# Transformer block: two attention layers, dense and capacity-routed expert feed-forward layers

A Trainium2 kernel in raw Bass, and a series of changes to it. Each change is traced through the code, then its result is given.

The kernel takes B = 16 tiles of 128 by 128 through attention to a context, a gated expert layer, a second attention with extra context rows, and a routed expert layer. PE does the matmuls and transposes into eight PSUM banks, ACT does exponentials and copies out of PSUM, DVE does reductions and residuals, and Pool builds masks, powers and products. Each of these engines runs its own software-pipelined loop in which `body(b)` works on several neighbouring tiles at once, in buffers indexed by the tile modulo 2 to 5. Counting semaphores, one per kind of step, order producers and consumers and also guard the reuse of banks and slots. Phases are separated by `engines_meet`, where the engines drain and wait for `phase_end`.

## The inputs

The reference program's inputs, by name, type and shape:

~~~text
x: float32 [16, 128, 128]
ctx_768: float32 [16, 128, 96]
L0_xattn_wq: float32 [128, 128]
L0_xattn_bq: float32 [128]
L0_xattn_wk: float32 [96, 128]
L0_xattn_bk: float32 [128]
L0_xattn_wv: float32 [96, 128]
L0_xattn_bv: float32 [128]
L0_xattn_wo: float32 [128, 128]
L0_xattn_bo: float32 [128]
L0_ffn_gate_w: float32 [8, 128]
L0_ffn_We: float32 [8, 128, 128]
L1_xattn_Wq: float32 [128, 1024]
L1_xattn_Wk: float32 [96, 1024]
L1_xattn_Wv: float32 [96, 1024]
L1_xattn_Wo: float32 [1024, 128]
L1_xattn_bo: float32 [128]
L1_xattn_q_down: float32 [128, 32]
L1_xattn_q_up: float32 [32, 1024]
L1_xattn_q_alpha: float32 [1]
L1_xattn_k_down: float32 [96, 32]
L1_xattn_k_up: float32 [32, 1024]
L1_xattn_k_alpha: float32 [1]
L1_xattn_v_down: float32 [96, 32]
L1_xattn_v_up: float32 [32, 1024]
L1_xattn_v_alpha: float32 [1]
L1_xattn_o_down: float32 [1024, 32]
L1_xattn_o_up: float32 [32, 128]
L1_xattn_o_alpha: float32 [1]
L1_xattn_Wk_ipa: float32 [96, 1024]
L1_xattn_Wv_ipa: float32 [96, 1024]
L1_ffn_router_w1: float32 [128, 128]
L1_ffn_router_w2: float32 [128, 16]
L1_ffn_w1: float32 [16, 128, 256]
L1_ffn_w2: float32 [16, 128, 256]
L1_ffn_w3: float32 [16, 256, 128]
~~~

## The kernel

This version passes the check below. Parts that the changes do not touch are left out, as marked.

~~~python
from contextlib import ExitStack
import concourse.bass as bass
from concourse import mybir
F32 = mybir.dt.float32
BF16 = mybir.dt.bfloat16
I32 = mybir.dt.int32
ALU = mybir.AluOpType
ACT = mybir.ActivationFunctionType
X = mybir.AxisListType.X
B, S, D = 16, 128, 128
C = 96
H = 16
D0 = D // H
D1 = 64
ID = H * D1
RANK = 32
IPA = 4
ORG = S - IPA
E0 = 8
E1, F1 = 16, 256
EG = E1 // 4
CAP = 32
EPS = 1e-5
CH = 4
NCH = H // CH
BANK = 512
def named(make, prefix, names):
    return type(prefix, (), {name: make(f"{prefix}_{name}") for name in names.split()})
def after(eng, sem, value):
    if not isinstance(value, int) or value >= 1:
        eng.wait_ge(sem, value)
def there(b):
    return not isinstance(b, int) or 0 <= b < B
def there_expert(e):
    return not isinstance(e, int) or e < E1
# ... lines 36 to 45 left out
def build_program(nc, T, out):
    with ExitStack() as ctx:
        def sb(name, shape, dt=F32):
            return ctx.enter_context(nc.sbuf_tensor(name, shape, dt))
        def sem(name):
            return ctx.enter_context(nc.semaphore(name))
        banks = ctx.enter_context(nc.psum_tensor("bank", [128, 8, BANK], F32))
# ... lines 53 to 55 left out
        MAXB = bank[0]
        SCB = bank[1:3]
        OB = bank[3:5]
        PB = bank[5:7]
        TB = bank[7]
        def tile_rows(i):
            return slice(32 * i, 32 * i + 32)
        def blocks(b_, rows=128):
            return b_[0:rows, :].rearrange("p (g n) -> p g n", g=CH)
# ... lines 65 to 77 left out
            def again(self):
                self.at = 0
            def take(self, shape, dt=F32):
                rows, dims = shape[0], shape[1:]
                n = 1
                for d in dims:
                    n *= d
                words = n if dt in (F32, I32) else n // 2
                assert self.at + words <= self.size, (self.at + words, self.size)
                flat = self.tile[0:rows, self.at:self.at + words]
                self.at += words
                if dt != F32:
                    flat = flat.bitcast(dt)
                letters = "abcde"[:len(dims)]
                return flat.rearrange(f"p ({' '.join(letters)}) -> p {' '.join(letters)}",
                                      **dict(zip(letters, dims)))
# ... lines 94 to 104 left out
        p0T = early.take([128, 2, CH, CH, 128])
        vm0 = early.take([128, 5, CH, 128])
        km0 = early.take([128, 3, CH, 128], BF16)
        early.take([128, 1024])
        attn0_slots = early.at
        k0T = sb("k0T", [128, 4, 128])
        v0T = sb("v0T", [128, 2, 128])
        q0T = sb("q0T", [128, 2, 128])
        q0_bf = sb("q0_bf", [128, 3, 128], BF16)
        xn_in = sb("xn_in", [128, 3, D])
        negmax0 = sb("negmax0", [128, 2, 128], BF16)
        negmax0T = sb("negmax0T", [128, 2, 128], BF16)
        rsum0 = sb("rsum0", [128, 2, 128])
# ... lines 118 to 215 left out
        ipa_v_dram = nc.dram_tensor("ipa_v_scratch", (B, 2 * IPA, 8, D), F32, kind="Internal").ap()
        block = ctx.enter_context(nc.Block())
        made = named(sem, "made", "ext consts ident hmask masks cols bias_w bias_p bias ones")
        got = named(sem, "got", "x0 x ctx0 ctx attn0 ffn0 attn1 ipa route stored")
        ln = named(sem, "ln", "stats mv veps rstd")
        phase_end = sem("phase_end")
        A = named(sem, "a", "ctx_tr cT xn xb tr xT qkv q_sb q_bf k_sb v_sb vm km qm smax maxed negT negT_sb "
                            "score exp pv rsum o proj x_new stats")
        F = named(sem, "f", "gate_tr gateT lower xn tr xT logit step ex slot y ys0 ys1 ysum x_new stats")
        W = named(sem, "w", "turned downT alpha zeros made taken out back")
        Z = named(sem, "z", "xn tr xT q q_sb k0 k1 k0_sb k1_sb v v_sb score maxed sub exp sum rsum norm turned p_sb o o_sb "
                            "proj x_new stats ipa_score ipa_step ipa_sub ipa_exp ipa_p ipa_turn ipa_pT")
        R = named(sem, "r", "wide count xn tr xT hid h logit step ex turned slot")
        G = named(sem, "g", "xn row turned oh got xg")
        X1 = named(sem, "x", "w0 w1 w2 w3 gv silu h eo eo_act eo_dve")
        w_in = (X1.w0, X1.w1, X1.w2, X1.w3)
        Y = named(sem, "y", "sum x_new stored")
# ... lines 233 to 235 left out
        FOLDS = 16
        def fold_bank(s):
            return OB[s] if s < 2 else bank[(6, 7, 0, 5)[(s - 2) % 4]]
        def engines_meet(eng, n):
            eng.drain().then_inc(phase_end, 1)
            eng.wait_ge(phase_end, 5 * n)
        def dve_xn(dve, Z, b, u):
            dve.tensor_scalar(xn[:, u, :], x_all[:, b, :], mv[:, b, 0:1], rstd[:, b, :],
                              ALU.subtract, ALU.mult).then_inc(Z.xn, 1)
        def dve_residual(dve, Z, t, add):
            dve.tensor_tensor(x_all[:, t, :], add, x_all[:, t, :], ALU.add).then_inc(Z.x_new, 1)
            dve.wait_ge(Z.x_new, t + 1)
        def dve_stats(dve, Z, t):
            dve.bn_stats(stats[:, t, :], x_all[:, t, :]).then_inc(Z.stats, 1)
# ... lines 250 to 324 left out
        def _(pool):
# ... lines 326 to 333 left out
            for base, way in ((0, 1), (D0 - 1, -1)):
                pool.wait_ge(made.hmask, 1 if way == 1 else 2)
                pool.affine_select(out=hmask[:, :], in_=hmask[:, :], compare_op=ALU.is_ge, fill=0.0, base=base,
                                   pattern=[[-D0 * way, H]], channel_multiplier=way).then_inc(made.hmask, 1)
            pool.tensor_copy(ext[:, :, :], ident[:, 0:C].unsqueeze(1).broadcast_to((128, 2, C))).then_inc(made.ext, 1)
            def rstds(n, first, end):
                pool.wait_ge(ln.veps, 2 * n - 1 if first == 0 else 2 * n)
                pool.tensor_tensor(rstd[:, first:end, 0], veps[:, first:end], minus_half[:, first:end], ALU.pow)\
                    .then_inc(ln.rstd, 1)
            for g in range(CH):
                cols = own_col[:, g, :].rearrange("p (i c) -> p i c", i=4)
                pool.memset(cols, 0.0).then_inc(made.cols, 1)
                pool.wait_ge(made.cols, 2 * g + 1)
                pool.memset(cols[:, :, D0 * g:D0 * g + D0], 1.0).then_inc(made.cols, 1)
            rstds(1, 0, 4)
            pool.memset(negmax0[:, :, :], 0.0).then_inc(made.consts, 1)
            wide0 = (128, CH, 128)
            own_rows = own_row[:, :].unsqueeze(2).broadcast_to(wide0)
            pool.wait_ge(made.masks, 1)
            pool.wait_ge(made.bias, 1)
            pool.wait_ge(made.cols, 2 * CH)
            def body(b):
                a, c = b + 4, b + 3
                if b == -3:
                    rstds(1, 4, B)
                if there(a):
                    pool.wait_ge(A.xn, a + 1)
                    pool.tensor_tensor(x_all[:, a, :], x_all[:, a, :], bias0[:, :], ALU.add).then_inc(A.xb, 1)
                if there(c):
                    pool.wait_ge(A.k_sb, c + 1)
                    after(pool, A.smax, 2 * (c - 2))
                    pool.tensor_tensor(km0[:, c % 3, :, :], k0T[:, c % 4, :].unsqueeze(1).broadcast_to(wide0), own_rows,
                                       ALU.mult).then_inc(A.km, 1)
                    pool.wait_ge(A.q_sb, c + 1)
                    after(pool, A.score, 2 * (c - 3))
                    pool.tensor_tensor(qm0[:, c % 4, :, :], q0T[:, c % 2, :].unsqueeze(1).broadcast_to(wide0), own_rows,
                                       ALU.mult).then_inc(A.qm, 1)
                    pool.wait_ge(A.v_sb, c + 1)
                    after(pool, A.pv, c - 4)
                    pool.tensor_tensor(vm0[:, c % 5, :, :], v0T[:, c % 2, :].unsqueeze(1).broadcast_to(wide0), own_col[:, :, :],
                                       ALU.mult).then_inc(A.vm, 1)
            for b in range(-4, B):
                body(b)
            rstds(2, 0, B - 2)
            rstds(2, B - 2, B)
            engines_meet(pool, 1)
            pool.memset(ipa_kT, 0.0).then_inc(W.zeros, 1)
# ... lines 381 to 390 left out
            for b in range(B):
                for n in range(CH):
                    pool.wait_ge(Z.rsum, CH * b + n + 1)
                    part = p1[:, b % 2, n, :, :]
                    pool.tensor_tensor(part, part, rsum1[:, b % 2, CH * n:CH * n + CH].unsqueeze(2).broadcast_to((128, CH, ORG)),
                                       ALU.mult).then_inc(Z.norm, 1)
            pool.memset(rw2_wide[:, :], 0.0).then_inc(R.wide, 1)
            pool.iota(count_i[:, :], [[1, 128]], base=0, channel_multiplier=0).then_inc(R.count, 1)
# ... lines 399 to 407 left out
            def body(b, u):
                pool.wait_ge(R.tr, 4)
                after(pool, G.got, b - 1)
                pool.tensor_copy(xn[:, u, :], xn_all[:, b, :]).then_inc(G.xn, 1)
# ... lines 412 to 419 left out
        def _(dve):
# ... lines 421 to 427 left out
            def first_statistics(first, end, loaded):
                dve.wait_ge(loaded, 16)
                for b in range(first, end):
                    dve_stats(dve, ln, b)
                variances(ln.stats, 1, first, end)
# ... lines 433 to 439 left out
            dve.wait_ge(made.masks, 2)
            dve.tensor_copy(pick0[:, :, :], first_row[:, :].unsqueeze(2).broadcast_to((128, CH, 128))).then_inc(made.masks, 1)
            def xn0_of(b):
                dve.tensor_scalar(xn_in[:, b % 3, :], x_all[:, b, :], mv[:, b, 0:1], rstd[:, b, :],
                                  ALU.subtract, ALU.mult).then_inc(A.xn, 1)
            dve.wait_ge(ln.rstd, 1)
            xn0_of(0)
            dve.wait_ge(got.attn0, 16 * 8)
            dve.tensor_copy(bv0_wide[:, :], bv0[:, :].broadcast_to((128, 128))).then_inc(made.bias_w, 1)
            dve.wait_ge(made.bias_p, 1)
            dve.tensor_tensor(bias0[:, :], OUT0[:, 0:D], bias0[:, :], ALU.add).then_inc(made.bias, 1)
            dve.wait_ge(made.consts, 2)
            def normalize(to, first, end, rstds_done, done):
                dve.wait_ge(ln.rstd, rstds_done)
                for b in range(first, end):
                    dve.tensor_scalar(to[:, b, :], x_all[:, b, :], mv[:, b, 0:1], rstd[:, b, :],
                                      ALU.subtract, ALU.mult).then_inc(done, 1)
            def maxima(m, pair):
                dve.wait_ge(A.smax, 2 * m + pair + 1)
                after(dve, A.negT, m - 1)
                to = negmax0[:, m % 2, :].rearrange("p (i r) -> p i r", i=4)[:, 2 * pair:2 * pair + 2, 0:CH]
                dve.tensor_reduce(to, MAX0.rearrange("p i (g n) -> p i g n", g=CH), X, ALU.max, negate=True)\
                    .then_inc(A.maxed, 1)
            def body(b):
                n, m, t, y = b + 1, b + 2, b - 1, b - 2
                if b == -3:
                    first_statistics(4, B, got.x)
                if there(m):
                    maxima(m, 0)
                if there(n):
                    dve.wait_ge(A.negT, n + 1)
                if there(y):
                    dve.wait_ge(A.proj, y + 1)
                    dve.wait_ge(A.xb, y + 1)
                    dve.tensor_tensor(x_all[:, y, :], OUT0[:, 384:512], x_all[:, y, :], ALU.add).then_inc(A.x_new, 1)
                if there(n):
                    dve.tensor_copy(negmax0T[:, n % 2, :], OUT0[:, 256:384]).then_inc(A.negT_sb, 1)
                if there(m):
                    maxima(m, 1)
                if there(y):
                    dve.wait_ge(A.x_new, y + 1)
                    dve_stats(dve, A, y)
                if b == -3:
                    dve.wait_ge(ln.rstd, 2)
                if there(b + 5):
                    xn0_of(b + 5)
                if there(t):
                    dve.wait_ge(A.pv, t + 1)
                    dve.reciprocal(rsum0[:, t % 2, :], OUT0[:, 128:256]).then_inc(A.rsum, 1)
                    dve.wait_ge(A.rsum, t + 1)
                    dve.tensor_tensor(o0T[:, t % 2, :], OUT0[:, 0:128], rsum0[:, t % 2, :], ALU.mult).then_inc(A.o, 1)
            for b in range(-4, B + 2):
                if b == B:
# ... lines 493 to 501 left out
            steps = 0
            def step(ins):
                nonlocal steps
                steps += 1
                ins.then_inc(F.step, 1)
                dve.wait_ge(F.step, steps)
            each, pairs = (128, B, E0), (128, B, E0, E0)
# ... lines 509 to 525 left out
            def body(b, u):
                t, half = b - 1, E0 // 2
                if there(b):
                    dve.wait_ge(F.y, b + 1)
                    dve.tensor_tensor(ys[:, u, half:E0, :], blocks((SCB, OB)[u][1]),
                                      ffn_w[:, b, half:E0].unsqueeze(2).broadcast_to((128, half, D)), ALU.mult)\
                        .then_inc(F.ys1, 1)
                if there(t):
                    dve.wait_ge(F.ysum, t + 1)
                    dve_residual(dve, F, t, ysum[:, 1 - u, :])
                if there(b):
                    dve.wait_ge(F.ys1, b + 1)
                    dve.wait_ge(F.ys0, 4 * b + 4)
                    dve.tensor_reduce(ysum[:, u, :], ys[:, u, :, :].rearrange("p e d -> p d e"), X, ALU.add)\
                        .then_inc(F.ysum, 1)
                if there(t):
                    dve_stats(dve, F, t)
# ... lines 543 to 552 left out
            engines_meet(dve, 2)
            dve.wait_ge(ln.rstd, 6)
            def xn1_of(b):
                dve_xn(dve, Z, b, b % 2)
            def shifted(b, n):
                got_s = bank[n][:, 0:CH * ORG].rearrange("p (c n) -> p c n", c=CH)
                dve.wait_ge(Z.score, CH * b + n + 1)
                dve.tensor_reduce(negmax1[:, b % 2, CH * n:CH * n + CH], got_s, X, ALU.max, negate=True).then_inc(Z.maxed, 1)
            def turned(t, n):
                dve.wait_ge(Z.turned, CH * t + n + 1)
                dve.tensor_copy(p1T[:, CH * n:CH * n + CH, :], blocks(bank[(4, 6, 5, 4)[n]], ORG)).then_inc(Z.p_sb, 1)
            def summed(b, n):
                dve.wait_ge(Z.exp, CH * b + n + 1)
                part = slice(CH * n, CH * n + CH)
                dve.tensor_reduce(sums1[:, b % 2, part], p1[:, b % 2, n, :, :], X, ALU.add).then_inc(Z.sum, 1)
                dve.wait_ge(Z.sum, CH * b + n + 1)
                dve.reciprocal(rsum1[:, b % 2, part], sums1[:, b % 2, part]).then_inc(Z.rsum, 1)
            def ipa_scores(f):
                dve.wait_ge(Z.ipa_score, f + 1)
                sc = bank[7][:, 0:H * IPA].rearrange("p (h j) -> p h j", h=H)
                dve.tensor_reduce(ipa_max[:, f % 2, :], sc, X, ALU.max).then_inc(Z.ipa_step, 1)
                dve.wait_ge(Z.ipa_step, f * 3 + 1)
                dve.tensor_tensor(ipa_s[:, f % 2, :, :], sc, ipa_max[:, f % 2, :].unsqueeze(2).broadcast_to((128, H, IPA)),
                                  ALU.subtract).then_inc(Z.ipa_sub, 1)
            def ipa_norm(f):
                dve.wait_ge(Z.ipa_exp, f + 1)
                dve.tensor_reduce(ipa_sum[:, f % 2, :], ipa_s[:, f % 2, :, :], X, ALU.add).then_inc(Z.ipa_step, 1)
                dve.wait_ge(Z.ipa_step, f * 3 + 2)
                dve.reciprocal(ipa_sum[:, f % 2, :], ipa_sum[:, f % 2, :]).then_inc(Z.ipa_step, 1)
                dve.wait_ge(Z.ipa_step, f * 3 + 3)
                dve.tensor_tensor(ipa_s[:, f % 2, :, :], ipa_s[:, f % 2, :, :],
                                  ipa_sum[:, f % 2, :].unsqueeze(2).broadcast_to((128, H, IPA)), ALU.mult)\
                    .then_inc(Z.ipa_p, 1)
            def body(b):
                f, t = b + 1, b - 1
                if there(b):
                    shifted(b, 0)
                if there(t):
                    turned(t, 0)
                if there(f):
                    ipa_scores(f)
                if there(b):
                    shifted(b, 1)
                if there(t):
                    turned(t, 1)
                if there(b):
                    summed(b, 0)
                    shifted(b, 2)
                if there(t):
                    turned(t, 2)
                if there(f):
                    ipa_norm(f)
                if there(b):
                    shifted(b, 3)
                if there(f):
                    dve.wait_ge(Z.k0, f + 1)
                    dve.tensor_copy(k1T[:, f % 2, 0:4, :], bank[6][:, 0:4 * ORG].rearrange("p (c n) -> p c n", c=4))\
                        .then_inc(Z.k0_sb, 1)
                if there(t):
                    turned(t, 3)
                if there(b):
                    summed(b, 1)
                    summed(b, 2)
                if there(f):
                    dve.wait_ge(Z.ipa_turn, f + 1)
                    dve.tensor_copy(ipa_pT[0:H * IPA, f % 3, :], bank[7][0:H * IPA, 0:128]).then_inc(Z.ipa_pT, 1)
                if there(b):
                    summed(b, 3)
                if there(t):
                    dve.wait_ge(Z.proj, t + 1)
                    dve_residual(dve, Z, t, bank[7][:, 0:D])
                    dve_stats(dve, Z, t)
                if there(b + 3):
                    xn1_of(b + 3)
# ... lines 627 to 689 left out
            def body(b, u):
                after(dve, G.turned, b - 1)
                for g in range(EG):
                    ins = dve.tensor_scalar(oh_bf[:, u, g, :], count[:, :], slot_at[:, b, g:g + 1], None, ALU.is_equal)
                ins.then_inc(G.row, 1)
# ... lines 695 to 705 left out
            def body(e, g, q):
                if there_expert(e + 1):
                    gated(e + 1, g, q + 1)
                for k in range(EG):
                    dve.tensor_scalar(ohw[:, e, k, :], count[:, :], slot_at[:, e, k:k + 1],
                                      slot_w[:, e, k:k + 1], ALU.is_equal, ALU.mult)
                dve.wait_ge(X1.eo, e + 1)
                for n in range(4):
                    ins = dve.tensor_copy(eo_rows(g, q, 1, n), eo_got(q, 1, n))
                ins.then_inc(X1.eo_dve, 1)
# ... lines 716 to 718 left out
            with dve.Fori(0, B // 2) as i:
                for u in range(2):
                    b = i * 2 + u
                    dve.wait_ge(Y.sum, b + 1)
                    dve.tensor_tensor(x_all[:, b, :], bank[u][:, 0:D], x_all[:, b, :], ALU.add).then_inc(Y.x_new, 1)
        @block.scalar
        def _(act):
            act.preload_act_table(ACT.Exp)
            act.wait_ge(got.attn0, 16 * 8)
            def body(b):
                a, c, n = b + 4, b + 3, b + 4
                if n < 4:
                    act.wait_ge(A.ctx_tr, n + 1)
                    act.activation(cT_all[:, 4 * n:4 * n + 4, :], blocks(SC0[:, n, :], C), ACT.Copy).then_inc(A.cT, 1)
                if there(c):
                    act.wait_ge(A.qkv, c + 1)
                if there(a):
                    act.wait_ge(A.tr, a + 1)
                    act.activation(xT[:, a % 2, :], TURN0[:, 0:128], ACT.Copy).then_inc(A.xT, 1)
                if there(c):
                    act.activation(k0T[:, c % 4, :], TURN0[:, 256:384], ACT.Identity, bias=bk0[:, :]).then_inc(A.k_sb, 1)
                    after(act, A.qm, c - 1)
                    act.activation(q0T[:, c % 2, :], TURN0[:, 128:256], ACT.Identity, bias=bq0[:, :]).then_inc(A.q_sb, 1)
                    act.activation(q0_bf[:, c % 3, :], TURN0[:, 128:256], ACT.Identity, bias=bq0[:, :]).then_inc(A.q_bf, 1)
                    after(act, A.vm, c - 1)
                    act.activation(v0T[:, c % 2, :], TURN0[:, 384:512], ACT.Copy).then_inc(A.v_sb, 1)
                if there(b):
                    after(act, A.pv, b - 1)
                    for pair in range(2):
                        act.wait_ge(A.score, 2 * b + pair + 1)
                        act.activation(p0T[:, b % 2, 2 * pair:2 * pair + 2, :, :],
                                       SC0[:, 2 * pair:2 * pair + 2, :].rearrange("p i (g n) -> p i g n", g=CH), ACT.Exp,
                                       scale=float(D0) ** -0.5).then_inc(A.exp, 1)
            for b in range(-4, B):
                body(b)
            engines_meet(act, 1)
            for n in range(4):
                act.wait_ge(F.tr, n + 1)
                act.activation(xT0[:, 4 * n:4 * n + 4, :], blocks(turn_bank[n]), ACT.Copy).then_inc(F.xT, 1)
            act.wait_ge(F.step, 3)
            act.activation(ew[:, :, :], ew[:, :, :], ACT.Exp).then_inc(F.ex, 1)
            act.wait_ge(got.attn1, 16 * 19)
            act.activation(alpha[:, :], alpha[:, :], ACT.Copy, scale=1.0 / RANK).then_inc(W.alpha, 1)
            act.wait_ge(W.alpha, 1)
            act.wait_ge(W.turned, 3)
            act.wait_ge(made.ext, 1)
            for n, to in enumerate((downT[:, 0, :], ext[C:C + RANK, 0, :], ext[C:C + RANK, 1, :])):
# ... lines 766 to 771 left out
            def take(s):
                act.wait_ge(W.made, s + 1)
                got_w = fold_bank(s)
                if s < 2:
                    to, got_w = wq1T[:, 4 * s:4 * s + 4, :], blocks(got_w)
                elif s < 6:
                    w, n = (wk1, wv1)[s // 2 - 1], s % 2
                    to, got_w = w[0:C, 512 * n:512 * n + 512], got_w[0:C, :]
                elif s < 8:
                    to, got_w = wo1[:, 4 * (s - 6):4 * (s - 6) + 4, :], blocks(got_w)
                elif s < 10:
                    to, got_w = wq1[:, 512 * (s - 8):512 * (s - 8) + 512], got_w[:, :]
                elif s < 12:
                    if s == 10:
                        act.wait_ge(W.zeros, 2)
                    to, got_w = (ipa_kT, ipa_vT)[s - 10], got_w[:, :].rearrange("p (c b j) -> p c b j", c=8, b=B)
                    act.activation(to[0:64, :, :, 0, :], got_w[0:64, :, :, :], ACT.Copy)
                    to, got_w = to[64:128, :, :, 1, :], got_w[64:128, :, :, :]
                elif s < 14:
                    n = s - 12
                    to = ipa_k[:, :, 32 * n:32 * n + 32].rearrange("p b (c r) -> p c b r", c=4)
                    got_w = got_w[:, :].rearrange("p (c b r) -> p c b r", c=4, b=B)
                else:
                    to, got_w = ipa_v_rows[:, 4 * (s - 14):4 * (s - 14) + 4, :], blocks(got_w)
                scale = D1 ** -0.5 if s < 2 or 8 <= s < 10 else 1.0
                act.activation(to, got_w, ACT.Copy, scale=scale).then_inc(W.taken, 1)
            take(0)
            take(1)
# ... lines 800 to 807 left out
                    act.activation(ys[:, b % 2, e, :], blocks((SCB, OB)[b % 2][0])[:, e, :], ACT.Copy,
                                   scale=ffn_w[:, b, e:e + 1]).then_inc(F.ys0, 1)
                if 5 + b < FOLDS:
                    take(5 + b)
            engines_meet(act, 2)
            def powers(b, n):
                act.wait_ge(Z.maxed, CH * b + n + 1)
                for c in range(CH):
                    ins = act.activation(p1[:, b % 2, n, c, :], bank[n][:, ORG * c:ORG * c + ORG], ACT.Exp,
                                         bias=negmax1[:, b % 2, CH * n + c:CH * n + c + 1])
                ins.then_inc(Z.exp, 1)
            def queries(f, n):
                act.wait_ge(Z.q, 2 * f + n + 1)
                act.activation(q1T[:, f % 2, 4 * n:4 * n + 4, :], blocks(bank[5 - n]), ACT.Copy).then_inc(Z.q_sb, 1)
            def outputs(t, n):
                act.wait_ge(Z.o, 2 * t + n + 1)
                act.activation(o1T[:, 4 * n:4 * n + 4, :], blocks(bank[5 - n]), ACT.Copy).then_inc(Z.o_sb, 1)
            def values(f, n):
                act.wait_ge(Z.v, 2 * f + n + 1)
                act.activation(v1[:, f % 2, 512 * n:512 * n + 512], bank[5 + n][0:ORG, :], ACT.Copy).then_inc(Z.v_sb, 1)
            def body(b):
                f, t = b + 1, b - 1
                if there(b):
                    powers(b, 0)
                if there(f):
                    queries(f, 0)
                if there(b):
                    powers(b, 1)
                if there(f):
                    queries(f, 1)
                    act.wait_ge(Z.ipa_sub, f + 1)
                    act.activation(ipa_s[:, f % 2, :, :], ipa_s[:, f % 2, :, :], ACT.Exp).then_inc(Z.ipa_exp, 1)
                if there(b):
                    powers(b, 2)
                if there(b):
                    powers(b, 3)
                if there(t):
                    outputs(t, 0)
                if there(f):
                    act.wait_ge(Z.k1, f + 1)
                    act.activation(k1T[:, f % 2, 4:8, :], bank[6][:, 0:4 * ORG].rearrange("p (c n) -> p c n", c=4), ACT.Copy)\
                        .then_inc(Z.k1_sb, 1)
                if there(t):
                    outputs(t, 1)
                if there(b + 2):
                    act.wait_ge(Z.tr, b + 3)
                    act.activation(xT[:, b % 2, :], bank[7][:, 0:128], ACT.Copy).then_inc(Z.xT, 1)
                if there(f):
                    values(f, 0)
                    values(f, 1)
# ... lines 858 to 861 left out
            for n in range(4):
                act.wait_ge(R.tr, n + 1)
                act.activation(xT4[:, n, :, :], blocks(bank[n]), ACT.Copy).then_inc(R.xT, 1)
            for n in range(4):
                act.wait_ge(R.hid, n + 1)
# ... lines 867 to 871 left out
            def body(b, u):
                t = b - 1
                if there(b):
                    act.wait_ge(G.turned, b + 1)
                    after(act, G.got, b - 1)
                    act.activation(oh[:, u, 0:4, 0:128], blocks(bank[u]), ACT.Copy).then_inc(G.oh, 1)
                if there(t):
                    act.wait_ge(G.got, t + 1)
                    act.activation(xgT[:, t, :, :], bank[2 + (1 - u)][:, :].rearrange("p (e s) -> p e s", e=E1), ACT.Copy)\
                        .then_inc(G.xg, 1)
# ... lines 882 to 894 left out
            def body(e, g, q):
                if there_expert(e + 1):
                    silus(e + 1, g, q + 1)
                act.wait_ge(X1.eo, e + 1)
                for n in range(4):
                    ins = act.activation(eo_rows(g, q, 0, n), eo_got(q, 0, n), ACT.Copy)
                ins.then_inc(X1.eo_act, 1)
            act.drain().then_inc(X1.eo_act, 2)
            experts(act, silus, body)
            engines_meet(act, 5)
        @block.tensor
        def _(pe):
            pe.wait_ge(made.ident, 4)
            pe.wait_ge(made.ones, 1)
            def turn_ctx(n):
                pe.wait_ge(got.ctx0 if n == 0 else got.ctx, 16)
                for k in range(4):
                    mm = pe.transpose(blocks(SC0[:, n, :], C)[:, k, :], ctx_all[:, 4 * n + k, :], ident[:, :])
                mm.then_inc(A.ctx_tr, 1)
            def maxima(m, pair):
                pe.wait_ge(A.km, m + 1)
                pe.wait_ge(A.q_bf, m + 1)
                after(pe, A.maxed, 2 * m + pair)
                for i in (2 * pair, 2 * pair + 1):
                    mm = pe.matmul(MAX0[:, i % 2, :], q0_bf[tile_rows(i), m % 3, :], km0[tile_rows(i), m % 3, :, :],
                                   start=True, stop=True)
                mm.then_inc(A.smax, 1)
            def scores(b):
                pe.wait_ge(A.negT_sb, b + 1)
                pe.wait_ge(A.qm, b + 1)
                pe.wait_ge(A.cT, 4)
                after(pe, A.exp, 2 * b)
                for g in range(CH):
                    for i in range(4):
                        pe.matmul(SC0[:, i, 128 * g:128 * g + 128], pick0[tile_rows(i), g, :], negmax0T[tile_rows(i), b % 2, :],
                                  start=(g == 0), stop=False)
                for i in range(4):
                    mm = pe.matmul(SC0[:, i, :], k0T[tile_rows(i), b % 4, :], qm0[tile_rows(i), b % 4, :, :],
                                   start=False, stop=True)
                    if i % 2 == 1:
                        mm.then_inc(A.score, 1)
            def values(t):
                pe.wait_ge(A.exp, 2 * t + 2)
                pe.wait_ge(A.vm, t + 1)
                after(pe, A.negT_sb, min(t + 3, B))
                after(pe, A.x_new, t)
                for part, of in ((0, vm0[:, t % 5, :, :]), (128, own_col)):
                    for g in range(CH):
                        for i in range(4):
                            mm = pe.matmul(OUT0[tile_rows(i), part:part + 128], of[:, g, tile_rows(i)],
                                           p0T[:, t % 2, i, g, :], start=(g == 0), stop=(g == CH - 1))
                mm.then_inc(A.pv, 1)
            def body(b):
                a, c, n, m, t, y = b + 4, b + 3, b + 1, b + 2, b - 1, b - 2
                if b + 4 < 4:
                    turn_ctx(b + 4)
                after(pe, A.xT, min(a, B))
                after(pe, A.v_sb, min(c, B))
                if there(a):
                    pe.wait_ge(A.xn, a + 1)
                    pe.transpose(TURN0[:, 0:128], xn_in[:, a % 3, :], ident[:, :]).then_inc(A.tr, 1)
                if there(c):
                    pe.wait_ge(A.xT, c + 1)
                    pe.wait_ge(A.cT, c // 4 + 1)
                    pe.matmul(TURN0[:, 256:384], wk0[:, :], cT_all[:, c, :], start=True, stop=True)
                    pe.matmul(TURN0[:, 128:256], wq0[:, :], xT[:, c % 2, :], start=True, stop=True)
                    pe.matmul(TURN0[:, 384:512], cT_all[:, c, :], wv0[:, :], start=True, stop=True).then_inc(A.qkv, 1)
                if there(m):
                    maxima(m, 0)
                if there(b):
                    scores(b)
                after(pe, A.o, min(y + 1, B))
                if there(y):
                    pe.matmul(OUT0[:, 384:512], o0T[:, y % 2, :], wo0[:, :], start=True, stop=True).then_inc(A.proj, 1)
                if there(n):
                    pe.wait_ge(A.maxed, 2 * n + 2)
                    pe.matmul(OUT0[:, 256:384], negmax0[:, n % 2, :], ident_bf[:, :], start=True, stop=True)\
                        .then_inc(A.negT, 1)
                if there(m):
                    maxima(m, 1)
                if there(t):
                    values(t)
            pe.wait_ge(got.attn0, 16 * 8)
            pe.wait_ge(made.bias_w, 1)
            pe.matmul(OUT0[:, 0:D], bv0_wide[:, :], wo0[:, :], start=True, stop=True).then_inc(made.bias_p, 1)
            pe.wait_ge(made.masks, 3)
            pe.wait_ge(made.bias, 1)
            for b in range(-4, B + 2):
                body(b)
# ... lines 984 to 986 left out
            def logits(n):
                pe.wait_ge(F.xT, n + 1)
                for b in range(4 * n, 4 * n + 4):
                    mm = pe.matmul(PB[0][:, E0 * b:E0 * b + E0], xT0[:, b, :], gateT[:, :], start=True, stop=True)
                mm.then_inc(F.logit, 1)
            for n in range(4):
                pe.wait_ge(F.xn, 4 * n + 4)
                if n == 3:
                    pe.wait_ge(F.gateT, 1)
# ... lines 996 to 1010 left out
            def fold(s):
# ... lines 1012 to 1045 left out
                mm.then_inc(W.made, 1)
            pe.wait_ge(F.xT, 4)
            pe.wait_ge(W.downT, 5)
            fold(0)
# ... lines 1050 to 1063 left out
                if 5 + b < FOLDS:
                    fold(5 + b)
            engines_meet(pe, 2)
            def scores(b, half):
                pe.wait_ge(Z.q_sb, 2 * b + half + 1)
                pe.wait_ge((Z.k0_sb, Z.k1_sb)[half], b + 1)
                after(pe, Z.exp, CH * (b - 1) + 2 * half + 2)
                for c in range(CH):
                    for odd in range(2):
                        rows = slice(D1 * odd, D1 * odd + D1)
                        mm = pe.matmul(bank[2 * half + odd][:, ORG * c:ORG * c + ORG], q1T[rows, b % 2, CH * half + c, :],
                                       k1T[rows, b % 2, CH * half + c, :], start=True, stop=True)
                        if c == CH - 1:
                            mm.then_inc(Z.score, 1)
            def turn(t, n, freed, count):
                pe.wait_ge(Z.norm, CH * t + n + 1)
                after(pe, freed, count)
                for c in range(CH):
                    mm = pe.transpose(blocks(bank[(4, 6, 5, 4)[n]], ORG)[:, c, :], p1[:, t % 2, n, c, :], ident[:, :])
                mm.then_inc(Z.turned, 1)
            def queries(f, n, freed, count):
                pe.wait_ge(Z.xT, f + 1)
                after(pe, freed, count)
                for c in range(4):
                    part = slice(512 * n + 128 * c, 512 * n + 128 * c + 128)
                    mm = pe.matmul(blocks(bank[5 - n])[:, c, :], wq1[:, part], xT[:, f % 2, :], start=True, stop=True)
                mm.then_inc(Z.q, 1)
            def keys(f, n, freed, count):
                after(pe, freed, count)
                for c in range(4):
                    part = slice(512 * n + 128 * c, 512 * n + 128 * c + 128)
                    mm = pe.matmul(bank[6][:, ORG * c:ORG * c + ORG], wk1[0:C, part], cT_all[:, f, 0:ORG], start=True, stop=True)
                mm.then_inc((Z.k0, Z.k1)[n], 1)
# ... lines 1097 to 1110 left out
            def body(b):
                f, t = b + 1, b - 1
                if there(b):
                    scores(b, 0)
                if there(t):
                    turn(t, 0, Z.o_sb, 2 * t)
                if there(f):
                    pe.wait_ge(Z.xT, f + 1)
                    after(pe, Z.x_new, b - 1)
                    pe.matmul(bank[7][:, 0:H * IPA], xT[:, f % 2, :], ipa_k[:, f, :], start=True, stop=True)\
                        .then_inc(Z.ipa_score, 1)
                    queries(f, 0, Z.v_sb, 2 * f - 1)
                if there(t):
                    turn(t, 1, Z.v_sb, 2 * min(f, B))
                if there(f):
                    queries(f, 1, *((Z.p_sb, CH * t + 1) if there(t) else (Z.q_sb, 2 * f)))
                if there(b):
                    scores(b, 1)
                if there(t):
                    turn(t, 2, *((Z.q_sb, 2 * f + 1) if there(f) else (Z.v_sb, 2 * B - 1)))
                if there(f):
                    keys(f, 0, *((Z.p_sb, CH * t + 2) if there(t) else (Z.v_sb, 2 * f)))
                if there(t):
                    turn(t, 3, *((Z.q_sb, 2 * f + 2) if there(f) else (Z.p_sb, CH * t + 1)))
                    outputs(t, 0, Z.p_sb, CH * t + 3)
                if there(f):
                    keys(f, 1, Z.k0_sb, f + 1)
                    pe.wait_ge(Z.ipa_p, f + 1)
                    pe.transpose(bank[7][0:H * IPA, 0:128], ipa_s[:, f % 2, :, :].rearrange("p h j -> p (h j)"), ident[:, :])\
                        .then_inc(Z.ipa_turn, 1)
                if there(t):
                    outputs(t, 1, Z.p_sb, CH * t + 4)
                if there(f):
                    values(f, 0, *((Z.o_sb, 2 * t + 1) if there(t) else (Z.q_sb, 2 * f + 1)))
                if there(b + 2):
                    pe.wait_ge(Z.xn, b + 3)
                    after(pe, Z.ipa_pT, f + 1)
                    pe.transpose(bank[7][:, 0:128], xn[:, b % 2, :], ident[:, :]).then_inc(Z.tr, 1)
                if there(f):
                    values(f, 1, Z.k1_sb, f + 1)
                if there(t):
                    pe.wait_ge(Z.o_sb, 2 * t + 2)
                    after(pe, Z.xT, min(b + 3, B))
                    after(pe, Z.ipa_pT, min(f + 1, B))
                    after(pe, Z.x_new, t)
                    for c in range(8):
                        pe.matmul(bank[7][:, 0:D], o1T[:, c, :], wo1[:, c, :], start=(c == 0), stop=False)
                    if t == 0:
                        pe.wait_ge(W.back, 16 * 8)
                    pe.matmul(bank[7][:, 0:D], ipa_pT[:, t % 3, :], ipa_v[:, t, :], start=False, stop=True).then_inc(Z.proj, 1)
            for b in range(-2, B + 1):
                body(b)
            engines_meet(pe, 3)
            pe.wait_ge(R.wide, 2)
            for n in range(4):
                pe.wait_ge(R.xn, 4 * n + 4)
                for k in range(4):
                    mm = pe.transpose(blocks(bank[n])[:, k, :], xn_all[:, 4 * n + k, :], ident[:, :])
                mm.then_inc(R.tr, 1)
            for n in range(4):
                pe.wait_ge(R.xT, n + 1)
                pe.matmul(bank[n][:, :], rw1[:, :], xT4[:, n, :, :], start=True, stop=True).then_inc(R.hid, 1)
            for b in range(B):
# ... lines 1174 to 1186 left out
            def body(b, u):
                t = b - 1
                if there(b):
                    pe.wait_ge(G.row, b + 1)
                    after(pe, G.oh, b - 1)
                    for g in range(EG):
                        mm = pe.matmul(blocks(bank[u])[:, g, :], oh_bf[:, u, g, :], ident_bf[:, :],
                                       start=True, stop=True)
                    mm.then_inc(G.turned, 1)
                if there(t):
                    pe.wait_ge(G.oh, t + 1)
                    pe.wait_ge(G.xn, t + 1)
                    after(pe, G.xg, t - 1)
                    pe.matmul(bank[2 + (1 - u)][:, :], xn[:, 1 - u, :], oh[:, 1 - u, 0:4, 0:128], start=True, stop=True)\
                        .then_inc(G.got, 1)
# ... lines 1202 to 1216 left out
            def body(e, g, q):
                if there_expert(e + 1):
                    inner(e + 1, g, q + 1)
                pe.wait_ge(X1.h, 2 * e + 2)
                pe.wait_ge(X1.eo_act, e + 1)
                pe.wait_ge(X1.eo_dve, e + 1)
                for k in range(4):
                    for c in range(2):
                        mm = pe.matmul(bank[4 + 2 * (q % 2) + k // 2][:, D * (k % 2):D * (k % 2) + D],
                                       hs[:, q % 2, c, 128 * k:128 * k + 128], ew3[:, q % 4, c, :],
                                       start=(c == 0), stop=(c == 1))
                mm.then_inc(X1.eo, 1)
# ... lines 1229 to 1236 left out
def kernel(**inputs):
# ... lines 1238 to 1242 left out
    for name, value in inputs.items():
        a = _np.ascontiguousarray(value)
        arrays[f"in_{name}_dram"] = a
        tensors[name] = nc.dram_tensor(f"in_{name}_dram", a.shape, mybir.dt.from_np(a.dtype), kind="ExternalInput").ap()
    out = nc.dram_tensor("out_0_dram", (B, S, D), F32, kind="ExternalOutput").ap()
# ... lines 1248 to 1251 left out
~~~

## The check

Each version is built for the chip and then run in the instruction-level simulator with its race detector on. The run must end, and the outputs must be finite and agree with the reference within bounds. A version can fail by a data race (a PSUM bank conflict among them), a semaphore race, a deadlock, NaN or inf, wrong values, a read of memory that it has not written, or a refusal by the build. The simulator fills memory that was never written with NaN and refuses most reads of bytes that still belong to an earlier tile.

## Change 1, to the kernel above

~~~diff
--- before.py
+++ after.py
@@ -108,7 +108,6 @@
         early.take([128, 1024])
         attn0_slots = early.at
         k0T = sb("k0T", [128, 4, 128])
-        v0T = sb("v0T", [128, 2, 128])
         q0T = sb("q0T", [128, 2, 128])
         q0_bf = sb("q0_bf", [128, 3, 128], BF16)
         xn_in = sb("xn_in", [128, 3, D])
@@ -219,7 +218,7 @@
         got = named(sem, "got", "x0 x ctx0 ctx attn0 ffn0 attn1 ipa route stored")
         ln = named(sem, "ln", "stats mv veps rstd")
         phase_end = sem("phase_end")
-        A = named(sem, "a", "ctx_tr cT xn xb tr xT qkv q_sb q_bf k_sb v_sb vm km qm smax maxed negT negT_sb "
+        A = named(sem, "a", "ctx_tr cT xn xb tr xT qkv q_sb q_bf k_sb vm km qm smax maxed negT negT_sb "
                             "score exp pv rsum o proj x_new stats")
         F = named(sem, "f", "gate_tr gateT lower xn tr xT logit step ex slot y ys0 ys1 ysum x_new stats")
         W = named(sem, "w", "turned downT alpha zeros made taken out back")
@@ -351,7 +350,6 @@
             own_rows = own_row[:, :].unsqueeze(2).broadcast_to(wide0)
             pool.wait_ge(made.masks, 1)
             pool.wait_ge(made.bias, 1)
-            pool.wait_ge(made.cols, 2 * CH)
             def body(b):
                 a, c = b + 4, b + 3
                 if b == -3:
@@ -368,10 +366,6 @@
                     after(pool, A.score, 2 * (c - 3))
                     pool.tensor_tensor(qm0[:, c % 4, :, :], q0T[:, c % 2, :].unsqueeze(1).broadcast_to(wide0), own_rows,
                                        ALU.mult).then_inc(A.qm, 1)
-                    pool.wait_ge(A.v_sb, c + 1)
-                    after(pool, A.pv, c - 4)
-                    pool.tensor_tensor(vm0[:, c % 5, :, :], v0T[:, c % 2, :].unsqueeze(1).broadcast_to(wide0), own_col[:, :, :],
-                                       ALU.mult).then_inc(A.vm, 1)
             for b in range(-4, B):
                 body(b)
             rstds(2, 0, B - 2)
@@ -461,28 +455,34 @@
                 dve.tensor_reduce(to, MAX0.rearrange("p i (g n) -> p i g n", g=CH), X, ALU.max, negate=True)\
                     .then_inc(A.maxed, 1)
             def body(b):
-                n, m, t, y = b + 1, b + 2, b - 1, b - 2
+                c, n, m, t, y = b + 3, b + 1, b + 2, b - 1, b - 2
                 if b == -3:
                     first_statistics(4, B, got.x)
+                if there(y):
+                    dve.wait_ge(A.proj, y + 1)
+                if there(n):
+                    dve.wait_ge(A.negT, n + 1)
+                    dve.tensor_copy(negmax0T[:, n % 2, :], OUT0[:, 256:384]).then_inc(A.negT_sb, 1)
+                if there(y):
+                    dve.wait_ge(A.xb, y + 1)
+                    dve_residual(dve, A, y, OUT0[:, 384:512])
                 if there(m):
                     maxima(m, 0)
-                if there(n):
-                    dve.wait_ge(A.negT, n + 1)
                 if there(y):
-                    dve.wait_ge(A.proj, y + 1)
-                    dve.wait_ge(A.xb, y + 1)
-                    dve.tensor_tensor(x_all[:, y, :], OUT0[:, 384:512], x_all[:, y, :], ALU.add).then_inc(A.x_new, 1)
-                if there(n):
-                    dve.tensor_copy(negmax0T[:, n % 2, :], OUT0[:, 256:384]).then_inc(A.negT_sb, 1)
-                if there(m):
-                    maxima(m, 1)
-                if there(y):
-                    dve.wait_ge(A.x_new, y + 1)
                     dve_stats(dve, A, y)
+                if there(c):
+                    dve.wait_ge(A.qkv, c + 1)
+                    dve.wait_ge(A.q_bf, c + 1)
+                    if there(b + 4):
+                        dve.wait_ge(A.xT, b + 5)
+                    dve.tensor_tensor(vm0[:, c % 5, :, :], TURN0[:, 384:512].unsqueeze(1).broadcast_to((128, CH, 128)),
+                                      own_col[:, :, :], ALU.mult).then_inc(A.vm, 1)
                 if b == -3:
                     dve.wait_ge(ln.rstd, 2)
                 if there(b + 5):
                     xn0_of(b + 5)
+                if there(m):
+                    maxima(m, 1)
                 if there(t):
                     dve.wait_ge(A.pv, t + 1)
                     dve.reciprocal(rsum0[:, t % 2, :], OUT0[:, 128:256]).then_inc(A.rsum, 1)
@@ -740,8 +740,6 @@
                     after(act, A.qm, c - 1)
                     act.activation(q0T[:, c % 2, :], TURN0[:, 128:256], ACT.Identity, bias=bq0[:, :]).then_inc(A.q_sb, 1)
                     act.activation(q0_bf[:, c % 3, :], TURN0[:, 128:256], ACT.Identity, bias=bq0[:, :]).then_inc(A.q_bf, 1)
-                    after(act, A.vm, c - 1)
-                    act.activation(v0T[:, c % 2, :], TURN0[:, 384:512], ACT.Copy).then_inc(A.v_sb, 1)
                 if there(b):
                     after(act, A.pv, b - 1)
                     for pair in range(2):
@@ -914,7 +912,7 @@
             def maxima(m, pair):
                 pe.wait_ge(A.km, m + 1)
                 pe.wait_ge(A.q_bf, m + 1)
-                after(pe, A.maxed, 2 * m + pair)
+                after(pe, A.maxed, 2 * m + pair - (1 - pair))
                 for i in (2 * pair, 2 * pair + 1):
                     mm = pe.matmul(MAX0[:, i % 2, :], q0_bf[tile_rows(i), m % 3, :], km0[tile_rows(i), m % 3, :, :],
                                    start=True, stop=True)
@@ -949,7 +947,7 @@
                 if b + 4 < 4:
                     turn_ctx(b + 4)
                 after(pe, A.xT, min(a, B))
-                after(pe, A.v_sb, min(c, B))
+                after(pe, A.vm, min(c, B))
                 if there(a):
                     pe.wait_ge(A.xn, a + 1)
                     pe.transpose(TURN0[:, 0:128], xn_in[:, a % 3, :], ident[:, :]).then_inc(A.tr, 1)
@@ -959,17 +957,17 @@
                     pe.matmul(TURN0[:, 256:384], wk0[:, :], cT_all[:, c, :], start=True, stop=True)
                     pe.matmul(TURN0[:, 128:256], wq0[:, :], xT[:, c % 2, :], start=True, stop=True)
                     pe.matmul(TURN0[:, 384:512], cT_all[:, c, :], wv0[:, :], start=True, stop=True).then_inc(A.qkv, 1)
-                if there(m):
-                    maxima(m, 0)
-                if there(b):
-                    scores(b)
                 after(pe, A.o, min(y + 1, B))
-                if there(y):
-                    pe.matmul(OUT0[:, 384:512], o0T[:, y % 2, :], wo0[:, :], start=True, stop=True).then_inc(A.proj, 1)
                 if there(n):
                     pe.wait_ge(A.maxed, 2 * n + 2)
                     pe.matmul(OUT0[:, 256:384], negmax0[:, n % 2, :], ident_bf[:, :], start=True, stop=True)\
                         .then_inc(A.negT, 1)
+                if there(y):
+                    pe.matmul(OUT0[:, 384:512], o0T[:, y % 2, :], wo0[:, :], start=True, stop=True).then_inc(A.proj, 1)
+                if there(m):
+                    maxima(m, 0)
+                if there(b):
+                    scores(b)
                 if there(m):
                     maxima(m, 1)
                 if there(t):
~~~

The change drops `v0T` and `A.v_sb`, has DVE form `vm0` straight from `TURN0`, reorders the DVE and PE bodies, and lowers the `A.maxed` count in `maxima(m, 0)`. Two things are to be checked: whether `own_col` is complete before DVE's first multiply reads it, and whether both reductions of tile m - 1 have read `MAX0` before `maxima(m, 0)` overwrites it.

Pool fills `own_col` with eight memsets (CH = 4, two per group) and calls `rstds(1, 0, 4)` after them, whose tensor op gives `ln.rstd` its first count. DVE passes `dve.wait_ge(ln.rstd, 1)` ahead of its loop; its first multiply into `vm0` comes at b = -3. The Trainium skill's page "GPSIMD Engine Reference" says that a core starts an instruction after finishing its share of the one before, and that completion needs all eight cores. The first count therefore implies finished memsets, and `own_col` is complete when DVE reads it.

DVE's two reductions of tile m-1 raise `A.maxed` to 2m-1 and 2m. The count in `maxima(m, 0)`, now 2m-1, covers only the first. In the reordered PE body n is m-1, and `pe.wait_ge(A.maxed, 2 * n + 2)`, a wait for 2m, stands above `maxima(m, 0)` for m from 1 to 15. Tile 0 has no earlier reduction. Pair 1 keeps 2m+1. Every write of `MAX0` follows the reduction before it.

Verdict: it passes the check.

Result: the version passed the check.

## Change 2, on top of change 1

~~~diff
--- before.py
+++ after.py
@@ -443,6 +443,7 @@
             dve.wait_ge(made.bias_p, 1)
             dve.tensor_tensor(bias0[:, :], OUT0[:, 0:D], bias0[:, :], ALU.add).then_inc(made.bias, 1)
             dve.wait_ge(made.consts, 2)
+            dve.wait_ge(made.cols, 2 * CH)
             def normalize(to, first, end, rstds_done, done):
                 dve.wait_ge(ln.rstd, rstds_done)
                 for b in range(first, end):
@@ -556,11 +557,12 @@
                 dve_xn(dve, Z, b, b % 2)
             def shifted(b, n):
                 got_s = bank[n][:, 0:CH * ORG].rearrange("p (c n) -> p c n", c=CH)
+                top_s = negmax1[:, b % 2, CH * n:CH * n + CH]
                 dve.wait_ge(Z.score, CH * b + n + 1)
-                dve.tensor_reduce(negmax1[:, b % 2, CH * n:CH * n + CH], got_s, X, ALU.max, negate=True).then_inc(Z.maxed, 1)
-            def turned(t, n):
-                dve.wait_ge(Z.turned, CH * t + n + 1)
-                dve.tensor_copy(p1T[:, CH * n:CH * n + CH, :], blocks(bank[(4, 6, 5, 4)[n]], ORG)).then_inc(Z.p_sb, 1)
+                dve.tensor_reduce(top_s, got_s, X, ALU.max).then_inc(Z.maxed, 1)
+                dve.wait_ge(Z.maxed, CH * b + n + 1)
+                dve.tensor_tensor(p1[:, b % 2, n, :, :], got_s, top_s.unsqueeze(2).broadcast_to((128, CH, ORG)),
+                                  ALU.subtract).then_inc(Z.sub, 1)
             def summed(b, n):
                 dve.wait_ge(Z.exp, CH * b + n + 1)
                 part = slice(CH * n, CH * n + CH)
@@ -587,19 +589,13 @@
                 f, t = b + 1, b - 1
                 if there(b):
                     shifted(b, 0)
-                if there(t):
-                    turned(t, 0)
                 if there(f):
                     ipa_scores(f)
                 if there(b):
                     shifted(b, 1)
-                if there(t):
-                    turned(t, 1)
                 if there(b):
                     summed(b, 0)
                     shifted(b, 2)
-                if there(t):
-                    turned(t, 2)
                 if there(f):
                     ipa_norm(f)
                 if there(b):
@@ -608,8 +604,6 @@
                     dve.wait_ge(Z.k0, f + 1)
                     dve.tensor_copy(k1T[:, f % 2, 0:4, :], bank[6][:, 0:4 * ORG].rearrange("p (c n) -> p c n", c=4))\
                         .then_inc(Z.k0_sb, 1)
-                if there(t):
-                    turned(t, 3)
                 if there(b):
                     summed(b, 1)
                     summed(b, 2)
@@ -809,11 +803,12 @@
                     take(5 + b)
             engines_meet(act, 2)
             def powers(b, n):
-                act.wait_ge(Z.maxed, CH * b + n + 1)
-                for c in range(CH):
-                    ins = act.activation(p1[:, b % 2, n, c, :], bank[n][:, ORG * c:ORG * c + ORG], ACT.Exp,
-                                         bias=negmax1[:, b % 2, CH * n + c:CH * n + c + 1])
-                ins.then_inc(Z.exp, 1)
+                act.wait_ge(Z.sub, CH * b + n + 1)
+                part = p1[:, b % 2, n, :, :]
+                act.activation(part, part, ACT.Exp).then_inc(Z.exp, 1)
+            def turned(t, n):
+                act.wait_ge(Z.turned, CH * t + n + 1)
+                act.activation(p1T[:, CH * n:CH * n + CH, :], blocks(bank[(4, 6, 5, 4)[n]], ORG), ACT.Copy).then_inc(Z.p_sb, 1)
             def queries(f, n):
                 act.wait_ge(Z.q, 2 * f + n + 1)
                 act.activation(q1T[:, f % 2, 4 * n:4 * n + 4, :], blocks(bank[5 - n]), ACT.Copy).then_inc(Z.q_sb, 1)
@@ -825,18 +820,26 @@
                 act.activation(v1[:, f % 2, 512 * n:512 * n + 512], bank[5 + n][0:ORG, :], ACT.Copy).then_inc(Z.v_sb, 1)
             def body(b):
                 f, t = b + 1, b - 1
+                if there(t):
+                    turned(t, 0)
                 if there(b):
                     powers(b, 0)
                 if there(f):
                     queries(f, 0)
+                if there(t):
+                    turned(t, 1)
                 if there(b):
                     powers(b, 1)
                 if there(f):
                     queries(f, 1)
                     act.wait_ge(Z.ipa_sub, f + 1)
                     act.activation(ipa_s[:, f % 2, :, :], ipa_s[:, f % 2, :, :], ACT.Exp).then_inc(Z.ipa_exp, 1)
+                if there(t):
+                    turned(t, 2)
                 if there(b):
                     powers(b, 2)
+                if there(t):
+                    turned(t, 3)
                 if there(b):
                     powers(b, 3)
                 if there(t):
@@ -1065,7 +1068,7 @@
             def scores(b, half):
                 pe.wait_ge(Z.q_sb, 2 * b + half + 1)
                 pe.wait_ge((Z.k0_sb, Z.k1_sb)[half], b + 1)
-                after(pe, Z.exp, CH * (b - 1) + 2 * half + 2)
+                after(pe, Z.sub, CH * (b - 1) + 2 * half + 2)
                 for c in range(CH):
                     for odd in range(2):
                         rows = slice(D1 * odd, D1 * odd + D1)
@@ -1125,7 +1128,7 @@
                 if there(b):
                     scores(b, 1)
                 if there(t):
-                    turn(t, 2, *((Z.q_sb, 2 * f + 1) if there(f) else (Z.v_sb, 2 * B - 1)))
+                    turn(t, 2, Z.q_sb, 2 * min(f, B - 1) + 1)
                 if there(f):
                     keys(f, 0, *((Z.p_sb, CH * t + 2) if there(t) else (Z.v_sb, 2 * f)))
                 if there(t):
@@ -1150,7 +1153,6 @@
                     pe.wait_ge(Z.o_sb, 2 * t + 2)
                     after(pe, Z.xT, min(b + 3, B))
                     after(pe, Z.ipa_pT, min(f + 1, B))
-                    after(pe, Z.x_new, t)
                     for c in range(8):
                         pe.matmul(bank[7][:, 0:D], o1T[:, c, :], wo1[:, c, :], start=(c == 0), stop=False)
                     if t == 0:
~~~

The change has DVE subtract the maxima into `p1`, moves `turned` to ACT, guards `scores` with `Z.sub`, changes `turn(t, 2)`'s wait, and removes PE's `Z.x_new` wait before the projection. Two things are to be checked: whether `bank[5]` is free at `turn(t, 2)` for the last tiles, and whether DVE's residual has read `bank[7]` before each next projection, through the last tile.

`turn(t, 2)` writes `bank[5]`. With a tile f, `Z.q_sb` at 2f+1 is ACT's read of `queries(f, 0)`, the bank's preceding use. At b = B-1 the preceding use is `values(B-1, 0)`, and `turn(t, 1)` has already waited for `Z.v_sb` at 2B. At b = B it is `outputs(B-2, 0)`, and `turn(t, 0)` has waited for `Z.o_sb` at 2t, which includes it. `bank[5]` is free.

DVE's residual of tile t-1 reads `bank[7]` late in its body(b-1), after that body's `summed(b - 1, 3)`. While f exists, `after(pe, Z.x_new, b - 1)` ahead of `Z.ipa_score` orders it. At b = B-1 `Z.o_sb` does, since ACT's `outputs(t, 1)` follows `powers(b, 3)`, which needs DVE's `shifted(b, 3)`.

At b = B neither remains. `Z.xT` and `Z.ipa_pT` are clamped to B and already reached; `Z.o_sb` leads back through `Z.turned` and `Z.norm` to `summed(B-1, 3)`, which precedes the residual of tile B-2. PE's last projection can write `bank[7]` while DVE reads it.

Verdict: it fails with a data race.

Result: the version failed with a data race.

~~~text
PsumBankConflict: PSUM bank conflict (core 0): PE WRITE(bank) and the earlier DVE READ(bank) both use PSUM bank 7, partitions 0-31, and nothing orders them: the earlier instruction is DVE instruction #726 and engine PE is only synchronized with DVE instructions through #725. Two engines may not access one 2048-byte PSUM bank within the same 32-partition quadrant at the same time, reads included and whether or not their bytes overlap (here partitions 0-127 on DVE and 0-127 on PE): the bank is one single-ported RAM per partition and the hardware does not arbitrate. On trn2 the NEFF runs to completion and NRT reports TRAINIUM_NC_ERROR_TYPE_PSUM_COLLISION (NRT_EXEC_COMPLETED_WITH_ERR, code 1004), a colliding read can return corrupted data and a colliding Activation or DVE write is mostly dropped; measured for every pairing of a PE write, an Activation read or write and a DVE read or write in one block, clean across quadrants and across banks. Order the two with a semaphore wait, or put them on different banks. (neuron-cc's scheduler fences such pairs, in a pass concourse does not run; Tile serializes the accesses to each PSUM bank.)
[cut]
~~~

## Change 3, on top of change 1

~~~diff
--- before.py
+++ after.py
@@ -443,6 +443,7 @@
             dve.wait_ge(made.bias_p, 1)
             dve.tensor_tensor(bias0[:, :], OUT0[:, 0:D], bias0[:, :], ALU.add).then_inc(made.bias, 1)
             dve.wait_ge(made.consts, 2)
+            dve.wait_ge(made.cols, 2 * CH)
             def normalize(to, first, end, rstds_done, done):
                 dve.wait_ge(ln.rstd, rstds_done)
                 for b in range(first, end):
@@ -556,11 +557,12 @@
                 dve_xn(dve, Z, b, b % 2)
             def shifted(b, n):
                 got_s = bank[n][:, 0:CH * ORG].rearrange("p (c n) -> p c n", c=CH)
+                top_s = negmax1[:, b % 2, CH * n:CH * n + CH]
                 dve.wait_ge(Z.score, CH * b + n + 1)
-                dve.tensor_reduce(negmax1[:, b % 2, CH * n:CH * n + CH], got_s, X, ALU.max, negate=True).then_inc(Z.maxed, 1)
-            def turned(t, n):
-                dve.wait_ge(Z.turned, CH * t + n + 1)
-                dve.tensor_copy(p1T[:, CH * n:CH * n + CH, :], blocks(bank[(4, 6, 5, 4)[n]], ORG)).then_inc(Z.p_sb, 1)
+                dve.tensor_reduce(top_s, got_s, X, ALU.max).then_inc(Z.maxed, 1)
+                dve.wait_ge(Z.maxed, CH * b + n + 1)
+                dve.tensor_tensor(p1[:, b % 2, n, :, :], got_s, top_s.unsqueeze(2).broadcast_to((128, CH, ORG)),
+                                  ALU.subtract).then_inc(Z.sub, 1)
             def summed(b, n):
                 dve.wait_ge(Z.exp, CH * b + n + 1)
                 part = slice(CH * n, CH * n + CH)
@@ -587,19 +589,13 @@
                 f, t = b + 1, b - 1
                 if there(b):
                     shifted(b, 0)
-                if there(t):
-                    turned(t, 0)
                 if there(f):
                     ipa_scores(f)
                 if there(b):
                     shifted(b, 1)
-                if there(t):
-                    turned(t, 1)
                 if there(b):
                     summed(b, 0)
                     shifted(b, 2)
-                if there(t):
-                    turned(t, 2)
                 if there(f):
                     ipa_norm(f)
                 if there(b):
@@ -608,8 +604,6 @@
                     dve.wait_ge(Z.k0, f + 1)
                     dve.tensor_copy(k1T[:, f % 2, 0:4, :], bank[6][:, 0:4 * ORG].rearrange("p (c n) -> p c n", c=4))\
                         .then_inc(Z.k0_sb, 1)
-                if there(t):
-                    turned(t, 3)
                 if there(b):
                     summed(b, 1)
                     summed(b, 2)
@@ -809,11 +803,12 @@
                     take(5 + b)
             engines_meet(act, 2)
             def powers(b, n):
-                act.wait_ge(Z.maxed, CH * b + n + 1)
-                for c in range(CH):
-                    ins = act.activation(p1[:, b % 2, n, c, :], bank[n][:, ORG * c:ORG * c + ORG], ACT.Exp,
-                                         bias=negmax1[:, b % 2, CH * n + c:CH * n + c + 1])
-                ins.then_inc(Z.exp, 1)
+                act.wait_ge(Z.sub, CH * b + n + 1)
+                part = p1[:, b % 2, n, :, :]
+                act.activation(part, part, ACT.Exp).then_inc(Z.exp, 1)
+            def turned(t, n):
+                act.wait_ge(Z.turned, CH * t + n + 1)
+                act.activation(p1T[:, CH * n:CH * n + CH, :], blocks(bank[(4, 6, 5, 4)[n]], ORG), ACT.Copy).then_inc(Z.p_sb, 1)
             def queries(f, n):
                 act.wait_ge(Z.q, 2 * f + n + 1)
                 act.activation(q1T[:, f % 2, 4 * n:4 * n + 4, :], blocks(bank[5 - n]), ACT.Copy).then_inc(Z.q_sb, 1)
@@ -825,18 +820,26 @@
                 act.activation(v1[:, f % 2, 512 * n:512 * n + 512], bank[5 + n][0:ORG, :], ACT.Copy).then_inc(Z.v_sb, 1)
             def body(b):
                 f, t = b + 1, b - 1
+                if there(t):
+                    turned(t, 0)
                 if there(b):
                     powers(b, 0)
                 if there(f):
                     queries(f, 0)
+                if there(t):
+                    turned(t, 1)
                 if there(b):
                     powers(b, 1)
                 if there(f):
                     queries(f, 1)
                     act.wait_ge(Z.ipa_sub, f + 1)
                     act.activation(ipa_s[:, f % 2, :, :], ipa_s[:, f % 2, :, :], ACT.Exp).then_inc(Z.ipa_exp, 1)
+                if there(t):
+                    turned(t, 2)
                 if there(b):
                     powers(b, 2)
+                if there(t):
+                    turned(t, 3)
                 if there(b):
                     powers(b, 3)
                 if there(t):
@@ -1065,7 +1068,7 @@
             def scores(b, half):
                 pe.wait_ge(Z.q_sb, 2 * b + half + 1)
                 pe.wait_ge((Z.k0_sb, Z.k1_sb)[half], b + 1)
-                after(pe, Z.exp, CH * (b - 1) + 2 * half + 2)
+                after(pe, Z.sub, CH * (b - 1) + 2 * half + 2)
                 for c in range(CH):
                     for odd in range(2):
                         rows = slice(D1 * odd, D1 * odd + D1)
@@ -1125,7 +1128,7 @@
                 if there(b):
                     scores(b, 1)
                 if there(t):
-                    turn(t, 2, *((Z.q_sb, 2 * f + 1) if there(f) else (Z.v_sb, 2 * B - 1)))
+                    turn(t, 2, Z.q_sb, 2 * min(f, B - 1) + 1)
                 if there(f):
                     keys(f, 0, *((Z.p_sb, CH * t + 2) if there(t) else (Z.v_sb, 2 * f)))
                 if there(t):
~~~

The change has DVE subtract the maxima into `p1`, moves `turned` to ACT, guards `scores` with `Z.sub`, adds a `made.cols` wait, and changes `turn(t, 2)`'s wait. Two things are to be checked: whether the subtract counted by `Z.sub` is the last reader of a score bank before `scores` refills it, and whether `bank[5]` is free at `turn(t, 2)` for the last tiles.

In `shifted(b, n)` DVE reads `bank[n]` twice: the maximum, then, after a wait on `Z.maxed`, the subtract that adds one to `Z.sub`. ACT's `powers` now reads and writes only `p1`. `scores(b, half)` refills banks 2 * half and 2 * half + 1 once `Z.sub` reaches `CH * (b - 1) + 2 * half + 2`. That count needs every subtract of tile b-1 up to n = 2 * half + 1, so both banks have had their last read. At b = 0 the values are -2 and 0, `after` adds no wait, and no earlier scores exist.

`turn(t, 2)` writes `bank[5]`. While f exists, `Z.q_sb` at 2f+1 marks ACT's read of `queries(f, 0)`, the preceding use. At b = B-1 the preceding use is `values(B-1, 0)`, count 2B-1 of `Z.v_sb`; PE has just passed `turn(t, 1)`, which waits for 2B. At b = B it is `outputs(B-2, 0)`, count 2B-3 of `Z.o_sb`, and `turn(t, 0)` waits for 2B-2. The bank is free each time.

Verdict: it passes the check.

Result: the version passed the check.

## Change 4, on top of change 3

~~~diff
--- before.py
+++ after.py
@@ -1128,11 +1128,11 @@
                 if there(b):
                     scores(b, 1)
                 if there(t):
-                    turn(t, 2, Z.q_sb, 2 * min(f, B - 1) + 1)
+                    turn(t, 2, *((Z.q_sb, 2 * f + 1) if there(f) else (Z.v_sb, 2 * B - 1)))
                 if there(f):
                     keys(f, 0, *((Z.p_sb, CH * t + 2) if there(t) else (Z.v_sb, 2 * f)))
                 if there(t):
-                    turn(t, 3, *((Z.q_sb, 2 * f + 2) if there(f) else (Z.p_sb, CH * t + 1)))
+                    turn(t, 3, Z.q_sb, 2 * min(f, B - 1) + 2)
                     outputs(t, 0, Z.p_sb, CH * t + 3)
                 if there(f):
                     keys(f, 1, Z.k0_sb, f + 1)
~~~

The change restores the two-way wait of `turn(t, 2)` and makes `turn(t, 3)` always wait on `Z.q_sb`, its count clamped at the last tile. Two things are to be checked: whether ACT's `turned(t, 0)` has read `bank[4]` before `turn(t, 3)` writes it, with and without a tile f, and whether every reader of `bank[5]` is done before `turn(t, 2)` writes it.

`turn(t, 0)` and `turn(t, 3)` both write `bank[4]`, and ACT's `turned(t, 0)` reads it and raises `Z.p_sb` to CH * t + 1. With a tile f, `queries(f, 1)` waits for that count before writing `bank[4]`, and `turn(t, 3)` then waits for ACT's read of it, `Z.q_sb` at 2f+2. The order holds.

At b = B-1 there is no f and t is B-2. The clamped count is 2B, which ACT reached in its body(b-1), before `turned(t, 0)`. The other waits on PE's way are no later, among them `Z.v_sb` at 2B and 2B-1, `Z.k1_sb` at B, and `Z.norm` of tile t, which rests on ACT's `powers` in body(b-1). PE can overwrite `bank[4]` while ACT reads it, the collision that the Trainium skill's page "PSUM — Partial Sum Buffer" describes.

For `bank[5]`, `turn(t, 2)` waits for `Z.q_sb` at 2f+1, or for `Z.v_sb` at 2B-1, the read of `values(B-1, 0)`. At b = B, `Z.o_sb` at 2t in `turn(t, 0)` covers `outputs(B-2, 0)`. Of the two, only `bank[4]` is unguarded.

Verdict: it fails with a data race.

Result: the version failed with a data race.

~~~text
PsumBankConflict: PSUM bank conflict (core 0): PE WRITE(bank) and the earlier Activation READ(bank) both use PSUM bank 4, partitions 0-31, and nothing orders them: the earlier instruction is Activation instruction #450 and engine PE is only synchronized with Activation instructions through #449. Two engines may not access one 2048-byte PSUM bank within the same 32-partition quadrant at the same time, reads included and whether or not their bytes overlap (here partitions 0-123 on Activation and 0-123 on PE): the bank is one single-ported RAM per partition and the hardware does not arbitrate. On trn2 the NEFF runs to completion and NRT reports TRAINIUM_NC_ERROR_TYPE_PSUM_COLLISION (NRT_EXEC_COMPLETED_WITH_ERR, code 1004), a colliding read can return corrupted data and a colliding Activation or DVE write is mostly dropped; measured for every pairing of a PE write, an Activation read or write and a DVE read or write in one block, clean across quadrants and across banks. Order the two with a semaphore wait, or put them on different banks. (neuron-cc's scheduler fences such pairs, in a pass concourse does not run; Tile serializes the accesses to each PSUM bank.)
[cut]
~~~
